# A change to a kernel

A Trainium2 kernel in Tile for eight cores. Each change is traced through the code before it is run; then its result is given, and at the end why.

## The inputs

From the reference program:

~~~python
kernel_name = 'mk_xattn_seq_d1_seqx_r4_582dd6'
~~~

The reference program's inputs, by name, type and shape, before any split over the cores:

~~~text
x: bfloat16 [8, 256, 1024]
ctx_4096: bfloat16 [8, 256, 1024]
L0_xattn_Wq: bfloat16 [1024, 1024]
L0_xattn_Aq: bfloat16 [1024, 16]
L0_xattn_Bq: bfloat16 [16, 1024]
L0_xattn_Wk: bfloat16 [1024, 256]
L0_xattn_Ak: bfloat16 [1024, 16]
L0_xattn_Bk: bfloat16 [16, 256]
L0_xattn_Wv: bfloat16 [1024, 256]
L0_xattn_Av: bfloat16 [1024, 16]
L0_xattn_Bv: bfloat16 [16, 256]
L0_xattn_Wo: bfloat16 [1024, 1024]
L0_xattn_Ao: bfloat16 [1024, 16]
L0_xattn_Bo: bfloat16 [16, 1024]
~~~

## The kernel

This version passes the check below.

~~~python
from concourse import mybir
from concourse.libnrt import CoreAddress, get_dma_mask_from_physical, logical_to_physical_core_id
from concourse.masks import make_identity
F32 = mybir.dt.float32
BF = mybir.dt.bfloat16
ACTF = mybir.ActivationFunctionType
ALU = mybir.AluOpType
AX = mybir.AxisListType
ENG = mybir.EngineType
SCALE = 1.0 / (32.0 ** 0.5)
L = "L0_xattn_"
def input_shard_spec():
    b = ("core_a", "core_b", "hbm")
    return {"x": (b, None, None), "ctx_4096": (b, None, None)}
def kernel(tc, ins, outs):
    nc = tc.nc
    with (
        tc.sbuf_pool(name="const", bufs=1) as cp,
        tc.sbuf_pool(name="work", bufs=2) as wp,
        tc.psum_pool(name="psum", bufs=1) as pp,
        tc.manual_schedule(engines={ENG.PE, ENG.Activation, ENG.DVE, ENG.Pool}),
    ):
        body(tc, nc, ins, outs[0], cp, wp, pp)
def body(tc, nc, ins, out, cp, wp, pp):
    pieces = [(0, 0, 1), (0, 1, 1), (0, 2, 1), (0, 3, 1), (1, 0, 1), (1, 1, 1), (1, 2, 1), (1, 3, 1)]
    every = {p: cp.tile([128, 7, 256 * p[2]], BF, name=f"every{p[0]}{p[1]}") for p in pieces}
    with tc.collective(replica_groups=[list(range(8))], shared_outs=[e[:] for e in every.values()],
                       sems=len(pieces) + 1) as cc:
        compute(tc, nc, ins, out, cp, wp, pp, every, cc)
def compute(tc, nc, ins, out, cp, wp, pp, every, cc):
    x = ins["x"]
    ctx = ins["ctx_4096"]
    P4 = [slice(32 * i, 32 * i + 32) for i in range(4)]
    turn = [0]
    def bank(shape, name, dt=F32, j=None):
        if j is None:
            j = turn[0]
            turn[0] = (j + 1) % 8
        return pp.tile(shape, dt, name=name, tag=f"bank{j}")
    def evac(eng, o, i):
        if eng is nc.scalar:
            eng.copy(out=o, in_=i)
        else:
            eng.tensor_copy(out=o, in_=i)
    ident = cp.tile([128, 128], BF, name="ident")
    ones = cp.tile([128, 128], BF, name="ones")
    akv = cp.tile([128, 8, 32], BF, name="akv")
    aq = cp.tile([128, 8, 32], BF, name="aq")
    ao = cp.tile([128, 8, 32], BF, name="ao")
    b4 = cp.tile([128, 2560], BF, name="b4")
    bq16 = cp.tile([16, 1024], BF, name="bq16")
    sel = cp.tile([16, 8, 16], BF, name="sel")
    bkv_s = cp.tile([128, 512], BF, name="bkv_s")
    half4 = cp.tile([128, 4], F32, name="half4")
    half = cp.tile([128, 2], F32, name="half")
    v1 = cp.tile([128, 2, 8, 33], BF, name="v1")
    nms = [cp.tile([128, 2, 128], BF, name=f"nm{j}") for j in range(2)]
    nc.scalar.preload_act_table_set("exp_and_others")
    nc.vector.memset(ones[:], 1.0)
    make_identity(nc, ident[:])
    nc.vector.memset(aq[:], 0.0)
    spin_src = cp.tile([128, 512], BF, name="spin_src")
    nc.vector.memset(spin_src[:], 1.0)
    junk = bank([128, 512], "junk", j=7)
    for _ in range(24):
        nc.tensor.matmul(junk[:, 0:128], lhsT=ones[:], rhs=ones[:], start=True, stop=True)
    for j in range(2):
        nc.vector.memset(nms[j][:], 0.0)
    nc.vector.memset(ao[:], 0.0)
    nc.vector.tensor_copy(out=sel[:], in_=ident[0:16, 0:16].rearrange("p (o r) -> p o r", o=1).to_broadcast([16, 8, 16]))
    nc.vector.memset(v1[:, :, :, 32:33], 1.0)
    ctx_n = cp.tile([128, 2, 1024], BF, name="ctx_n")
    x_n = cp.tile([128, 2, 1024], BF, name="x_n")
    wk = [cp.tile([128, 4, 256], BF, name=f"wk{h}") for h in range(2)]
    wv = cp.tile([128, 8, 256], BF, name="wv")
    wq = [[cp.tile([128, 4, 512], BF, name=f"wq{g}{h}") for h in range(2)] for g in range(2)]
    wqp = [[cp.tile([128, 4, 4, 128], BF, name=f"wqp{g}{h}") for h in range(2)] for g in range(2)]
    wo = cp.tile([128, 8, 1024], BF, name="wo")
    ak_s = cp.tile([128, 8, 16], BF, name="ak_s")
    av_s = cp.tile([128, 8, 16], BF, name="av_s")
    aq_s = cp.tile([128, 8, 16], BF, name="aq_s")
    ao_s = cp.tile([128, 8, 16], BF, name="ao_s")
    def pk(name):
        return ins[L + name].rearrange("(p k) n -> p k n", k=8)
    wq_v = pk("Wq")
    def load_wq(g):
        for h in range(2):
            nc.sync.dma_start(out=wq[g][h][:], in_=wq_v[:, 4 * h:4 * h + 4, g * 512:(g + 1) * 512])
    def rep8(w):
        return w.rearrange("(o r) n -> o r n", o=1).to_broadcast([8, 16, w.shape[1]])
    nc.scalar.dma_start(out=aq_s[:], in_=pk("Aq"))
    for t in range(2):
        nc.sync.dma_start(out=x_n[:, t, :], in_=x[0, t * 128:(t + 1) * 128, :])
    nc.sync.dma_start(out=bq16[:], in_=ins[L + "Bq"][:, :])
    load_wq(0)
    nc.sync.dma_start(out=ak_s[:], in_=pk("Ak"))
    nc.sync.dma_start(out=av_s[:], in_=pk("Av"))
    for t in range(2):
        nc.sync.dma_start(out=ctx_n[:, t, :], in_=ctx[0, t * 128:(t + 1) * 128, :])
    nc.sync.dma_start(out=bkv_s[:, 0:256], in_=rep8(ins[L + "Bk"]))
    nc.sync.dma_start(out=bkv_s[:, 256:512], in_=rep8(ins[L + "Bv"]))
    for h in range(2):
        nc.sync.dma_start(out=wk[h][:], in_=pk("Wk")[:, 4 * h:4 * h + 4, :])
    nc.sync.dma_start(out=wv[:], in_=pk("Wv"))
    load_wq(1)
    wo_v = ins[L + "Wo"].rearrange("(g i r d) n -> i d g r n", g=2, i=4, r=4)
    for i in range(4):
        for g in range(2):
            nc.sync.dma_start(out=wo[P4[i], 4 * g:4 * g + 4, :], in_=wo_v[i, :, g])
    nc.sync.dma_start(out=b4[:, 1536:2560], in_=rep8(ins[L + "Bo"]))
    nc.gpsimd.memset(half4[:], 1.0)
    nc.gpsimd.affine_select(out=half4[:], in_=half4[:], pattern=[[-32, 4]], base=0, channel_multiplier=1,
                            compare_op=ALU.is_ge, fill=0.0)
    nc.gpsimd.affine_select(out=half4[:], in_=half4[:], pattern=[[32, 4]], base=15, channel_multiplier=-1,
                            compare_op=ALU.is_ge, fill=0.0)
    nc.gpsimd.tensor_copy(out=aq[:, :, 0:16], in_=aq_s[:])
    nc.gpsimd.tensor_copy(out=akv[:, :, 0:16], in_=ak_s[:])
    nc.gpsimd.tensor_copy(out=akv[:, :, 16:32], in_=av_s[:])
    ao_v = ins[L + "Ao"].rearrange("(g i r d) n -> i d g r n", g=2, i=4, r=4)
    for i in range(4):
        for g in range(2):
            nc.gpsimd.dma_start(out=ao_s[P4[i], 4 * g:4 * g + 4, :], in_=ao_v[i, :, g])
    ctxT = cp.tile([128, 8, 256], BF, name="ctxT")
    xT = cp.tile([128, 8, 256], BF, name="xT")
    kT = cp.tile([128, 2, 256], BF, name="kT")
    qTa = cp.tile([128, 2, 2, 128], BF, name="qTa")
    qTb = [[cp.tile([128, 2, 128], BF, name=f"qTb{qc}{u}") for u in range(1, 4)] for qc in range(2)]
    qT = [[qTb[qc][u - 1][:] if u else qTa[:, qc] for u in range(4)] for qc in range(2)]
    cT = [cp.tile([128, 8, 128], BF, name=f"cT{qc}") for qc in range(2)]
    outb = {p: cp.tile([128, 256 * p[2]], BF, name=f"outb{p[0]}{p[1]}") for p in every}
    def transpose_in(src, dst, engs, js=(None, None)):
        v = src.rearrange("p (h k) -> p k h", k=8)
        for h in range(2):
            ps = bank([128, 4, 128], "tps", BF, js[h])
            for k in range(4):
                nc.tensor.transpose(ps[:, k, :], v[:, 4 * h + k, :], ident[:])
            evac(engs[h], dst[:, 4 * h:4 * h + 4, :], ps[:])
    def lora_mm(a, src, n, c0, c1, ps, j):
        if ps is None:
            ps = bank([128, n], "aps", j=j)
        for k in range(c0, c1):
            nc.tensor.matmul(ps[P4[k % 4], :], lhsT=a[:, k, :], rhs=src[:, k, :], start=(k < 4), stop=(k >= 4))
        return ps
    def lora_ev(ps, n, name, eng):
        t = cp.tile([128, n], BF, name=name)
        if eng is nc.scalar:
            eng.mul(out=t[:], in_=ps[:], mul=2.0)
        else:
            eng.tensor_scalar_mul(t[:], ps[:], 2.0)
        return t
    def lora_a(a, src, n, name, eng, j=None):
        return lora_ev(lora_mm(a, src, n, 0, 8, None, j), n, name, eng)
    def permute_wq(g, h, eng, k0=0, k1=4):
        evac(eng, wqp[g][h][:, k0:k1].rearrange("p k r (i d) -> p k r i d", i=4),
             wq[g][h][:, k0:k1].rearrange("p k (i r d) -> p k r i d", i=4, r=4))
    def bq_rep(g, j):
        ps = bank([128, 512], "bqps", j=j)
        nc.tensor.matmul(ps[:], lhsT=sel[:].rearrange("k a b -> k (a b)"), rhs=bq16[:, g * 512:(g + 1) * 512],
                         start=True, stop=True)
        return ps
    def bq_ev(g, ps, eng):
        evac(eng, b4[:, 512 + g * 512:1024 + g * 512].rearrange("p (r i d) -> p r i d", r=4, i=4),
             ps[:].rearrange("p (i r d) -> p r i d", i=4, r=4))
    def q_half(ps, r, h):
        for k in range(4):
            nc.tensor.matmul(ps[:], lhsT=wqp[0][h][:, k, r, :], rhs=xT[:, 4 * h + k, 0:ps.shape[1]],
                             start=(h == 0 and k == 0), stop=False)
        if h:
            b0 = 512 + r * 128
            nc.tensor.matmul(ps[:], lhsT=b4[:, b0:b0 + 128], rhs=tq[:, 0:ps.shape[1]], start=False, stop=True)
    def Q(qc, u, j, eng, ps=None, two=None):
        g = u // 2
        qs = slice(qc * 128, qc * 128 + 128)
        if ps is None and two is None:
            ps = bank([128, 2, 128], "qps", j=j)[:]
        def part(o, jj, h):
            r = 2 * (u % 2) + jj
            for k in range(4 * h, 4 * h + 4):
                nc.tensor.matmul(o, lhsT=wqp[g][h][:, k % 4, r, :], rhs=xT[:, k, qs], start=(k == 0), stop=False)
            if h:
                b0 = 512 + g * 512 + r * 128
                nc.tensor.matmul(o, lhsT=b4[:, b0:b0 + 128], rhs=tq[:, qs], start=False, stop=True)
        if two is not None:
            os = [bank([128, 128], "qps", j=j) for j in two]
            for h in range(2):
                for jj in range(2):
                    part(os[jj][:], jj, h)
            for jj in range(2):
                evac(eng, qT[qc][u][:, jj, :], os[jj][:])
            return
        for jj in range(2):
            for h in range(2):
                part(ps[:, jj, :], jj, h)
        evac(eng, qT[qc][u], ps)
    def k_mm(ps, g, h):
        for k in range(4):
            nc.tensor.matmul(ps[:], lhsT=wk[h][:, k, g * 128:(g + 1) * 128], rhs=ctxT[:, 4 * h + k, :],
                             start=(h == 0 and k == 0), stop=False)
    def k_end(ps, g, eng):
        nc.tensor.matmul(ps[:], lhsT=b4[:, g * 128:(g + 1) * 128], rhs=tkv[:], start=False, stop=True)
        evac(eng, kT[:, g, :], ps[:])
    def V_mm(o, t, g):
        ts = slice(t * 128, (t + 1) * 128)
        for k in range(8):
            nc.tensor.matmul(o, lhsT=ctxT[:, k, ts], rhs=wv[:, k, g * 128:(g + 1) * 128], start=(k == 0), stop=False)
        nc.tensor.matmul(o, lhsT=tkv[:, ts], rhs=b4[:, 256 + g * 128:384 + g * 128], start=False, stop=True)
    def V_ev(o, t0, t1, g, eng):
        evac(eng, v1[:, t0:t1, 4 * g:4 * g + 4, 0:32], o)
    units = [(qc, u) for qc in range(2) for u in range(4)]
    st = {}
    def S(n, X):
        qc, u = units[n]
        pss = [bank([128, 2, 256], "sps", j=j) for j in X]
        for r in range(2):
            for i in range(4):
                nc.tensor.matmul(pss[i][:, r, :], lhsT=qT[qc][u][P4[i], r, :], rhs=kT[P4[i], u // 2, :],
                                 start=True, stop=True)
        st["s", n] = pss
    def smax(n, i):
        nc.vector.tensor_reduce(out=nms[n % 2][:, :, 32 * i], in_=st["s", n][i][:], op=ALU.max, axis=AX.X,
                                negate=True)
    def M(n, j):
        ps = bank([128, 2, 128], "mps", BF, j)
        for r in range(2):
            nc.tensor.transpose(ps[:, r, :], nms[n % 2][:, r, :], ident[:])
        mT = wp.tile([128, 2, 128], BF, name="mT", tag="mT")
        nc.scalar.copy(out=mT[:], in_=ps[:])
        st["mT", n] = mT
    def C(c, j, eng, ps=None):
        if ps is None:
            ps = bank([128, 2, 128], "cps", BF, j)
        qc, u = units[c]
        for r in range(2):
            nc.tensor.transpose(ps[:, r, :], st["o", c][:, r], ident[:])
        st["c", c] = ps
        if eng is not None:
            C_ev(c, eng)
    def C_ev(c, eng):
        qc, u = units[c]
        evac(eng, cT[qc][:, 2 * u:2 * u + 2, :], st["c", c][:])
    def T(n, X):
        qc, u = units[n]
        g = u // 2
        mT = st["mT", n]
        pss = [bank([128, 2, 2, 128], "stps", j=j) for j in X]
        for t in range(2):
            for i in range(4):
                nc.tensor.matmul(pss[i][:, t], lhsT=kT[P4[i], g, t * 128:(t + 1) * 128], rhs=qT[qc][u][P4[i], :, :],
                                 start=True, stop=False)
            for i in range(4):
                nc.tensor.matmul(pss[i][:, t], lhsT=ones[32 * i:32 * i + 1, :], rhs=mT[32 * i:32 * i + 1],
                                 start=False, stop=True)
        st["t", n] = pss
        st["pt", n] = [wp.tile([128, 2, 2, 128], BF, name=f"pt{i}") for i in range(4)]
    def exps(n, i):
        nc.scalar.activation(st["pt", n][i][:], st["t", n][i][:], ACTF.Exp, scale=SCALE)
    def PV(n, j, ps=None):
        g = units[n][1] // 2
        pts = st["pt", n]
        if ps is None:
            ps = bank([128, 2, 4, 33], "pvps", j=j)
        for i in range(4):
            for r in range(2):
                for t in range(2):
                    nc.tensor.matmul(ps[:, r, i, :], lhsT=pts[i][:, t, r, :], rhs=v1[:, t, 4 * g + i, :],
                                     start=(t == 0), stop=(t == 1))
        st["pv", n] = ps
    def norm(n, c=None, cj=None):
        ps = st["pv", n]
        rl = wp.tile([128, 8, 1], F32, name="rl", tag="rl")
        nc.vector.reciprocal(out=rl[:], in_=ps[:].rearrange("p r i d -> p (r i) d")[:, :, 32:33])
        if c is not None:
            C(c, cj, nc.vector)
        o = wp.tile([128, 2, 128], BF, name="o", tag="o")
        nc.vector.tensor_tensor(out=o[:].rearrange("p r (i d) -> p (r i) d", d=32),
                                in0=ps[:].rearrange("p r i d -> p (r i) d")[:, :, 0:32],
                                in1=rl[:].to_broadcast([128, 8, 32]), op=ALU.mult)
        st["o", n] = o
    def out_mm(qc, m, c0, c1, j=None):
        if c0 == 0:
            st["out", qc, m] = bank([128, 256], "ops", j=j)
        for c in range(c0, c1):
            nc.tensor.matmul(st["out", qc, m][:], lhsT=cT[qc][:, c, :], rhs=wo[:, c, m * 256:(m + 1) * 256],
                             start=(c == 0), stop=False)
    def out_res(qc, m):
        nc.tensor.matmul(st["out", qc, m][:], lhsT=ident[:], rhs=x_n[:, qc, m * 256:(m + 1) * 256],
                         start=False, stop=False)
    def out_end(qc, m):
        nc.tensor.matmul(st["out", qc, m][:], lhsT=to[qc][:], rhs=b4[:, 1536 + m * 256:1792 + m * 256],
                         start=False, stop=True)
    def out_ev(qc, m, eng):
        p = [p for p in every if p[0] == qc and p[1] <= m < p[1] + p[2]][0]
        o = outb[p][:, (m - p[1]) * 256:(m - p[1] + 1) * 256]
        ps = st["out", qc, m]
        if eng is nc.scalar:
            eng.copy(out=o, in_=ps[:])
        else:
            eng.tensor_tensor(out=o, in0=ps[:], in1=x_n[:, qc, m * 256:(m + 1) * 256], op=ALU.add)
    total = 0
    for r in range(1, 8):
        a = logical_to_physical_core_id(r, 0)
        total += bin(get_dma_mask_from_physical(a, logical_to_physical_core_id(0, 0))).count("1")
    def send(p):
        dst, src, sem = every[p], outb[p], cc.sems[list(every).index(p)]
        first = p == list(every)[0]
        ov = out[:, p[0] * 128:(p[0] + 1) * 128, p[1] * 256:(p[1] + p[2]) * 256].rearrange("b p f -> p b f")
        for arm in tc.SwitchCoreId([ENG.Pool, ENG.SP], n=256):
            rank = arm.logical % 8
            if rank == 0:
                if first:
                    cc.wait_entry_barrier(synchronizes=[dst[:]])
                cc.wait_inc(sem, total, acquire=[dst[:]])
                nc.gpsimd.dma_start(out=ov[:, 0, :], in_=src[:])
                nc.sync.dma_start(out=ov[:, 1:8, :], in_=dst[:])
            else:
                root = logical_to_physical_core_id(arm.logical - rank, arm.node_id_4)
                ca = CoreAddress.from_physical(root)
                mask = get_dma_mask_from_physical(int(arm) % 128, root)
                cc.remote_dma(dst[:, rank - 1, :], src[:], remote_sem=sem, pid=ca.pnc,
                              routing_id=ca.rid, dma_engine_mask=mask, local_sem=cc.sems[-1])
                if p == list(every)[-1]:
                    cc.wait_inc(cc.sems[-1], bin(mask).count("1") * len(every),
                                acquire_for_writing=[o[:] for o in outb.values()])
    to = {}
    V_, A_ = nc.vector, nc.scalar
    warm = bank([128, 512], "warm", j=7)
    def spin(n):
        for _ in range(n):
            nc.tensor.matmul(warm[:], lhsT=ones[:], rhs=spin_src[:], start=True, stop=True)
    for t in range(2):
        transpose_in(x_n[:, t, :], xT[:, :, t * 128:(t + 1) * 128], (V_, A_), (2 * t, 2 * t + 1))
    permute_wq(0, 0, V_)
    bps = [bq_rep(g, 5 + g) for g in range(2)]
    tq = lora_a(aq, xT, 256, "tq", A_, 4)
    bq_ev(0, bps[0], A_)
    qps = [bank([128, 256 if r < 2 else 128], "qps", j=r) for r in range(4)]
    for r in range(4):
        q_half(qps[r], r, 0)
    permute_wq(0, 1, V_)
    spin(1)
    bq_ev(1, bps[1], V_)
    V_.tensor_reduce(out=half[:, 0:1], in_=half4[:], op=ALU.add, axis=AX.X)
    V_.tensor_scalar(out=half[:, 1:2], in0=half[:, 0:1], scalar1=-1.0, scalar2=1.0, op0=ALU.mult, op1=ALU.add)
    def q_done(r):
        q_half(qps[r], r, 1)
        if r < 2:
            A_.copy(out=qTa[:, :, r, :], in_=qps[r][:].rearrange("p (c q) -> p c q", c=2))
        else:
            A_.copy(out=qTb[0][0][:, r - 2, :], in_=qps[r][:])
    q_done(0)
    for t in range(2):
        transpose_in(ctx_n[:, t, :], ctxT[:, :, t * 128:(t + 1) * 128], (V_, A_), (4 + 2 * t, 5 + 2 * t))
    q_done(1)
    for w in range(2):
        V_.tensor_scalar(out=b4[:, w * 256:(w + 1) * 256], in0=bkv_s[:, w * 256:(w + 1) * 256],
                         scalar1=half[:, w:w + 1], scalar2=None, op0=ALU.mult)
    tkv = lora_a(akv, ctxT, 256, "tkv", A_, 4)
    kps = bank([128, 256], "kps", j=5)
    k_mm(kps, 0, 0)
    k_mm(kps, 0, 1)
    k_end(kps, 0, A_)
    q_done(2)
    q_done(3)
    def K(g, j, eng):
        ps = bank([128, 256], "kps", j=j)
        for h in range(2):
            k_mm(ps, g, h)
        k_end(ps, g, eng)
    X, t4 = [0, 1, 2, 3], [4, 5, 6, 7]
    S(0, X)
    for i in range(4):
        smax(0, i)
    permute_wq(1, 0, nc.gpsimd, 0, 3)
    for k in range(4):
        permute_wq(1, 1, nc.gpsimd, k, k + 1)
    nc.gpsimd.tensor_copy(out=ao[:, :, 0:16], in_=ao_s[:])
    K(1, t4[0], A_)
    permute_wq(1, 0, A_, 3, 4)
    vps = bank([128, 2, 4, 32], "vps", j=t4[1])
    for g in range(2):
        V_mm(vps[:, g].rearrange("p h d -> p (h d)"), 0, g)
    A_.copy(out=v1[:, 0, :, 0:32].rearrange("p (g h) d -> p g h d", g=2), in_=vps[:])
    M(0, X[3])
    S(1, t4)
    X, t4 = t4, X
    def steady(n):
        T(n, t4)
        for i in range(3):
            exps(n, i)
        for i in range(3):
            smax(n + 1, i)
        exps(n, 3)
        if n < 2:
            both = bank([128, 512], "both", j=X[0])
            V_mm(both[:, 256:384], 1, n)
            Q(0, 2 + n, None, A_, both[:, 0:256].rearrange("p (j q) -> p j q", j=2))
            V_ev(both[:, 256:384].rearrange("p (o h d) -> p o h d", o=1, h=4), 1, 2, n, A_)
        else:
            Q(1, n - 1, X[0], A_)
        smax(n + 1, 3)
        if n > 0:
            PV(n - 1, X[2])
            norm(n - 1, n - 2 if n > 1 else None, X[1])
        M(n + 1, X[3])
        S(n + 2, t4)
    for n in range(5):
        steady(n)
        X, t4 = t4, X
    T(5, t4)
    for i in range(3):
        exps(5, i)
    smax(6, 0)
    both = bank([128, 512], "both", j=X[0])
    C(3, None, None, both[:, 0:128].bitcast(BF).rearrange("p (r q) -> p r q", r=2))
    PV(4, None, both[:, 128:392].rearrange("p (r i d) -> p r i d", r=2, i=4))
    smax(6, 1)
    C_ev(3, V_)
    out_mm(0, 0, 0, 6, X[1])
    smax(6, 2)
    la = lora_mm(ao, cT[0], 128, 0, 8, None, X[2])
    out_mm(0, 0, 6, 8)
    to[0] = lora_ev(la, 128, "to0", A_)
    exps(5, 3)
    smax(6, 3)
    norm(4)
    out_end(0, 0)
    M(6, X[3])
    S(7, t4)
    out_ev(0, 0, V_)
    send((0, 0, 1))
    X, t4 = t4, X
    T(6, t4)
    for i in range(4):
        exps(6, i)
    for i in range(4):
        smax(7, i)
    out_mm(0, 1, 0, 8, X[0])
    out_end(0, 1)
    PV(5, t4[0])
    C(4, t4[1], None)
    M(7, X[3])
    out_ev(0, 1, V_)
    send((0, 1, 1))
    norm(5)
    C_ev(4, V_)
    X, t4 = t4, X
    T(7, t4)
    for i in range(4):
        exps(7, i)
    PV(6, X[2])
    C(5, X[1], V_)
    norm(6)
    out_mm(0, 2, 0, 8, X[3])
    out_end(0, 2)
    out_ev(0, 2, V_)
    send((0, 2, 1))
    C(6, X[1], V_)
    la = lora_mm(ao, cT[1], 128, 0, 4, None, X[0])
    PV(7, X[2])
    norm(7)
    out_mm(0, 3, 0, 6, X[3])
    C(7, X[1], V_)
    out_mm(0, 3, 6, 8)
    out_end(0, 3)
    out_ev(0, 3, V_)
    send((0, 3, 1))
    lora_mm(ao, cT[1], 128, 4, 8, la, None)
    to[1] = lora_ev(la, 128, "to1", A_)
    for m in range(4):
        out_mm(1, m, 0, 8, t4[m])
        out_end(1, m)
        out_ev(1, m, V_)
        send((1, m, 1))
~~~

## The check

Each version is built for the chip and then run in the instruction-level simulator with its race detector on. The run must end, and the outputs must be finite and agree with the reference within bounds. A version can fail by a data race, a semaphore race, a deadlock, NaN or inf, wrong values, a read of memory that it has not written, or a refusal by the build. The simulator fills memory that was never written with NaN and refuses most reads of bytes that still belong to an earlier tile. Tile gives a tile its slot at its first write; tiles of one tag take their slots in the order in which the code first writes them, while other ready work may be reordered; a deadlock over slots is found when the kernel is built.

## Change 1, to the kernel above

~~~diff
--- before.py
+++ after.py
@@ -213,11 +213,12 @@
         pss = [bank([128, 2, 256], "sps", j=j) for j in X]
         for r in range(2):
             for i in range(4):
-                nc.tensor.matmul(pss[i][:, r, :], lhsT=qT[qc][u][P4[i], r, :], rhs=kT[P4[i], u // 2, :],
+                nc.tensor.matmul(pss[2 * r + i // 2][:, i % 2, :], lhsT=qT[qc][u][P4[i], r, :], rhs=kT[P4[i], u // 2, :],
                                  start=True, stop=True)
         st["s", n] = pss
     def smax(n, i):
-        nc.vector.tensor_reduce(out=nms[n % 2][:, :, 32 * i], in_=st["s", n][i][:], op=ALU.max, axis=AX.X,
+        r, i0 = i // 2, 2 * (i % 2)
+        nc.vector.tensor_reduce(out=nms[n % 2][:, r].rearrange("p (i d) -> p i d", d=32)[:, i0:i0 + 2, 0], in_=st["s", n][i][:], op=ALU.max, axis=AX.X,
                                 negate=True)
     def M(n, j):
         ps = bank([128, 2, 128], "mps", BF, j)
~~~

### Trace

1. Hunk by hunk.
 - In `S`, the output changes from `pss[i][:, r, :]` to `pss[2 * r + i // 2][:, i % 2, :]`. It touches the four "sps" tiles, under tags `bank{j}` for j in X. The operands, `start=True, stop=True` and issue order stay.
 - In `smax`, the reduce still reads `st["s", n][i][:]`, but writes `nms[n % 2][:, r]` viewed as `p i d`, columns `i0:i0 + 2`, element 0, in place of `[:, :, 32 * i]`.

2. Are the indices of `S` in range, and is every byte written? For r=0 and i=0,1,2,3, the targets are pss[0] half 0, pss[0] half 1, pss[1] half 0 and pss[1] half 1. For r=1 they are pss[2] halves 0 and 1, then pss[3] halves 0 and 1. Eight writes cover eight distinct halves, so the reduces meet no unwritten bytes.

3. Does `smax` put each maximum where `M` expects it? The passing layout places (r, head i) at `nms[:, r, 32*i]`. New i=0 gives r=0, i0=0, so columns 0 and 32 of row 0. Here i=1 gives columns 64 and 96 of row 0, i=2 gives columns 0 and 32 of row 1, and i=3 gives columns 64 and 96 of row 1. Tile pss[1] holds r=0, heads 2 and 3, which matches. The output is [128, 2], the reduce of [128, 2, 256] along X. The values are right and the access is an ordinary SBUF write by VectorE, with an input from PSUM.

4. Does `start=True` on the second half destroy the first? Each tile is 2*256*4 = 2048 bytes, one bank. The second matmul's flag clears the bits of the whole bank but leaves the data, and each half is one complete matmul with nothing added later. No value is lost by the flags.

5. Do slots change hands differently? First writes now come in the order pss[0], pss[1], pss[2], pss[3], each under its own tag, still X[0] to X[3]. The later claims remain behind the same numbered reduces: in the tail, `both` at X[0] follows `smax(6, 0)`, `out_mm` at X[1] follows `smax(6, 1)`, `lora_mm` at X[2] follows `smax(6, 2)`, and `M` at X[3] follows `smax(6, 3)`. No new cycle appears.

6. Which part of the array issues each write? `lhsT=qT[qc][u][P4[i], r, :]` and `rhs=kT[P4[i], u // 2, :]` span partitions 32i to 32i+31, so K=32 and the row tile is i. The output starts at partition 0 and covers all 128. For `S(0, X)` with X=[0,1,2,3], r=0, the consecutive writes are row tile 0 to bank 0 columns 0-255, row tile 1 to bank 0 columns 256-511, row tile 2 to bank 1, and row tile 3 to bank 1. Before, row tile i alone wrote pss[i].

7. Can those neighbours be in flight together? The Trainium skill, "TensorE: Matmul & The Clock Gate", states that matmuls on distinct row groups run concurrently, starting about 4 ns apart. Streaming 256 columns takes over 100 ns, so the row tile 0 and row tile 1 writes overlap almost entirely. Disjoint columns do not help: "PSUM — Partial Sum Buffer" says different row tiles may not access one bank at the same time, and measures error 1004 at four or more fp32 columns per matmul. Here there are 256 columns in all four quadrants.

8. Does anything order the pair? Tile gives two TensorE instructions queue order only, which does not cover different row tiles in one bank. `S` has no wait or other instruction between i=0 and i=1. A middle call, `S(4, t4)`, and the last, `S(7, t4)`, repeat the pairs (0,1) and (2,3) for both r. In `T`, by contrast, both the K=32 matmul and the `ones[32 * i:32 * i + 1, :]` matmul for head i go to pss[i], so row tile i keeps its bank.

9. Weighing: the reduce layout, flags and slots close. What stays open is the pair of concurrent row tiles in one bank, met on the first `S(0, X)`, independent of scheduling of other engines. The forecast is a PSUM bank conflict reported as a race, ahead of any numerical comparison.

Verdict before the run: it fails with a data race (chance of passing: 8 in 100).

### Result

The version failed with a data race.

~~~text
concourse.bass_interp.WorkerRaceCondition: Worker process crashed during simulation: 1 (exit code 1), 2 (exit code 1), 3 (exit code 1), 4 (exit code 1), 5 (exit code 1), 6 (exit code 1), 7 (exit code 1), 8 (exit code 1)
Worker 1 raised bass_rust.PsumBankConflict: PSUM bank conflict (core 0): PE WRITE(sps_386) and the earlier PE WRITE(sps_386) both use PSUM bank 1, partitions 0-31, and nothing orders them: the earlier instruction is PE instruction #242 and engine PE is only synchronized with PE instructions through #220. PSUM collision: two Tensor Engine matmuls from different row tiles (stationary operands at SBUF partitions 0 and 32, tiling mode 32x128) write the same PSUM bank quadrant (partitions 0-127 and 0-127) without ordering. The PE array runs different row tiles of one tiling mode concurrently; on tr [cut]
Prior Instruction I-390 :  PE Matmult wait:S[Activation_88]>=10 out=[dt.float32@sps_386_set:[[512, 128], [1, 256]]] in=[dt.bfloat16@kT_229_set:[[512, 32], [1, 256]], dt.bfloat16@qTa_230_set:[[512, 32], [1, 128]]] start_tensor_calc=True stop_tensor_calc=True tile_size=(32, 128) tile_position=(0, 0) ldweights=False  layer=timed_kernel
Current Instruction I-391 :  PE Matmult out=[dt.float32@sps_386_set+256:[[512, 128], [1, 256]]] in=[dt.bfloat16@kT_229_set+16384:[[512, 32], [1, 256]], dt.bfloat16@qTa_230_set+16384:[[512, 32], [1, 128]]] start_tensor_calc=True stop_tensor_calc=True tile_size=(32, 128) tile_position=(32, 0) ldweights=False  update:S[PE_88]+=2 layer=timed_kernel
Prior Instruction Traceback:
File "kernel.py", line 23, in kernel
body(tc, nc, ins, outs[0], cp, wp, pp)
File "kernel.py", line 29, in body
compute(tc, nc, ins, out, cp, wp, pp, every, cc)
File "kernel.py", line 371, in compute
S(0, X)
~~~

## Trying a fix

Steps 6 to 8 found this fault: instructions I-390 and I-391 are heads 0 and 1 of r=0 in `S(0, X)`, row tiles (0, 0) and (32, 0), both writing `sps_386`. The repair gives both one full row tile, multiplying K by zeros outside each head, so the new layout stays.

~~~diff
--- before.py
+++ after.py
@@ -45,4 +45,5 @@
     ident = cp.tile([128, 128], BF, name="ident")
     ones = cp.tile([128, 128], BF, name="ones")
+    kz = cp.tile([128, 2, 4, 256], BF, name="kz")
     akv = cp.tile([128, 8, 32], BF, name="akv")
     aq = cp.tile([128, 8, 32], BF, name="aq")
@@ -68,4 +69,5 @@
         nc.vector.memset(nms[j][:], 0.0)
     nc.vector.memset(ao[:], 0.0)
+    nc.vector.memset(kz[:], 0.0)
     nc.vector.tensor_copy(out=sel[:], in_=ident[0:16, 0:16].rearrange("p (o r) -> p o r", o=1).to_broadcast([16, 8, 16]))
     nc.vector.memset(v1[:, :, :, 32:33], 1.0)
@@ -200,4 +202,6 @@
         nc.tensor.matmul(ps[:], lhsT=b4[:, g * 128:(g + 1) * 128], rhs=tkv[:], start=False, stop=True)
         evac(eng, kT[:, g, :], ps[:])
+        for i in range(4):
+            evac(eng, kz[P4[i], g, i, :], ps[P4[i], :])
     def V_mm(o, t, g):
         ts = slice(t * 128, (t + 1) * 128)
@@ -214,5 +218,5 @@
         for r in range(2):
             for i in range(4):
-                nc.tensor.matmul(pss[2 * r + i // 2][:, i % 2, :], lhsT=qT[qc][u][P4[i], r, :], rhs=kT[P4[i], u // 2, :],
+                nc.tensor.matmul(pss[2 * r + i // 2][:, i % 2, :], lhsT=qT[qc][u][:, r, :], rhs=kz[:, u // 2, i, :],
                                  start=True, stop=True)
         st["s", n] = pss
~~~

With K=128 every score matmul uses the whole array, so queue order suffices within a bank, as it already does for `V_mm` into `vps`. Rows outside head i multiply finite queries by zero, so values stay. `kz` adds 4096 bytes per partition to roughly 145 KB, which fits. Its copies precede each use and read `kps` before its bank passes on. The remaining risk is a second fault in the unexecuted `smax` layout, judged small. Chance of passing: 88 in 100.

The patched version passed the check.

The patched version passed, so simulation accepts the whole-array products and the regrouped reduce; it was not run on a chip. The patch cures the fault: no bank in `S` gets two row tiles. It gives up `S`'s concurrent K=32 products and adds four copies per `k_end`. The forecast's "every score matmul uses the whole array" holds in `S` only; `T` recomputes scores with K=32, one row tile per bank.

## Why change 1 failed

The PSUM page of the Trainium skill gives the rule: different row tiles may not write one bank and quadrant at the same time. Before the change, `pss[i][:, r, :]` gave each row tile its own bank.

A chip would likely be harmed too: the PSUM page measures error 1004 for such writes at four or more fp32 columns, and these are 256 wide. This kernel on a chip is not run.

The trace in hindsight. The forecast was right. Steps 6 to 8 decided it.

Step 6 is false in its bank numbers, first in "row tile 0 to bank 0 columns 0-255". The tag is `bank0`, but the message places `sps_386` in PSUM bank 1. The argument needs only a shared bank, so it stands. The physical bank of the second pair is not printed, but step 6's "bank 1" for row tiles 2 and 3 is false too: `sps_386` fills bank 1, and the second pair's tile has its own tag and slot.

The recount of the indices in steps 2 and 3, the 2048 bytes in step 4 and the 106.7 ns behind step 7 holds. The patched version keeps the output halves, flags and reduces of steps 2 to 4, and its outputs agree with the reference. For the placement in step 3 that is weak evidence: `norm` divides by a sum taken with the same maxima, so a moderately wrong maximum would cancel. The recount carries that step. Step 5 is borne out: both versions built without a deadlock over slots, and the patched one ran to the end.

To carry over. When a change regroups the outputs of matmuls that use only some row groups of the array, list for each PSUM bank and quadrant which start partitions of the stationary operand write it. Two row tiles of one tiling mode in one bank and quadrant need ordering beyond PE queue order, even at disjoint columns.
